# A change to a kernel

A Trainium2 kernel in raw Bass. Each change is traced through the code before it is run; then its result is given, and at the end why.

## The inputs

From the reference program:

~~~python
kernel_name = 'mk_xattn_ffn_d1_seqx_r4_1aa149'
~~~

The reference program's inputs, by name, type and shape:

~~~text
x: float32 [16, 100, 512]
ctx_2048: float32 [16, 361, 512]
mask_BxS2_bk0: bool [16, 361]
L0_xattn_norm_w: float32 [512]
L0_xattn_wq: float32 [512, 512]
L0_xattn_wk: float32 [512, 512]
L0_xattn_wv: float32 [512, 512]
L0_xattn_wo: float32 [512, 512]
L0_xattn_wg: float32 [512, 512]
L0_ffn_in_gamma: float32 [512]
L0_ffn_in_beta: float32 [512]
L0_ffn_agg_w: float32 [512, 512]
L0_ffn_agg_b: float32 [512]
L0_ffn_pn_gamma: float32 [512]
L0_ffn_pn_beta: float32 [512]
L0_ffn_d1_w: float32 [512, 2048]
L0_ffn_d1_b: float32 [2048]
L0_ffn_d2_w: float32 [2048, 512]
L0_ffn_d2_b: float32 [512]
L0_ffn_bc_w: float32 [512, 512]
L0_ffn_bc_b: float32 [512]
L0_ffn_gate_w: float32 [512, 512]
L0_ffn_gate_b: float32 [512]
L0_ffn_out_gamma: float32 [512]
L0_ffn_out_beta: float32 [512]
~~~

## The kernel

This version passes the check below. Parts that the changes do not touch are left out, as marked.

~~~python
from contextlib import ExitStack
import concourse.bass as bass
from concourse import mybir
F32 = mybir.dt.float32
F32R = mybir.dt.float32r
BF16 = mybir.dt.bfloat16
I32 = mybir.dt.int32
ALU = mybir.AluOpType
ACT = mybir.ActivationFunctionType
AX_X = mybir.AxisListType.X
B, L, D, M = 16, 100, 512, 361
NH, HD = 16, 32
P = 128
KD = D // P
GB = 4
NG = B // GB
GL = GB * L
F = 2048
FJ = F // D
FS = F // P
STEPS = 4
TAIL = M // 4
HEAD_ROWS = M - TAIL
SCALE = float(HD) ** -0.5
EPS_LN, EPS_IN = 1e-5, 1e-6
# ... lines 26 to 33 left out
        self.units = 8
        self.lots = GB if full else 1
        self.group_units = self.units * self.lots
        self.lot_keys = self.keys * (1 if full else GB)
        self.chunks = [(c, min(P, self.keys - c)) for c in range(0, self.keys, P)]
        self.v_tiles = len(self.chunks) if full else GB
# ... lines 40 to 46 left out
def xattn_ffn(nc, a):
    ctx = ExitStack()
    with ctx:
        def sb(name, shape, dt=F32):
            return ctx.enter_context(nc.sbuf_tensor(name, shape, dt))
        def sem(name):
            return ctx.enter_context(nc.semaphore(name))
        def parts_at(names, at):
            out = []
            for name, n in names:
                out.append(nc.alloc_sbuf_tensor_at(name, [P, KD, n], F32R, offset=at, align_bytes=32))
                at += KD * n * 4
            return out
        x = sb("x", [L, B, D])
        at_w = nc.sbuf_base
# ... lines 62 to 71 left out
        c_arena = sb("c_arena", [P, 2888])
# ... lines 73 to 84 left out
        ident = sb("ident", [P, P])
        pick = sb("pick", [P, B])
        ones = sb("ones", [1, B])
# ... lines 88 to 101 left out
        rstd1 = sb("rstd1", [L, B])
# ... lines 103 to 115 left out
        agg, bc = (o_arena[:, i * KD * D:(i + 1) * KD * D].rearrange("p (k n) -> p k n", k=KD) for i in range(2))
        wq_h, wq_l, wg_h, wg_l = parts_at([("wq_h", D), ("wq_l", D), ("wg_h", D), ("wg_l", D)], at_w)
# ... lines 118 to 123 stand in the diff
                 "wo": (stage, wo_h, wo_l, False), "fg": (stage, fg_h, fg_l, False)}
        d1 = w_arena[:, :].rearrange("p (k n) -> p k n", k=KD)
# ... lines 126 to 128 left out
        d2 = kv_arena[:, :].rearrange("p (k n) -> p k n", k=FS)
# ... lines 130 to 134 left out
        probs = [c_arena[0:L, KD * M + i * UNIT:KD * M + (i + 1) * UNIT] for i in range(2)]
        hid = parts = c_arena[:, 0:D]
        z_t = c_arena[:, D:D + FS * B]
        thought = c_arena[0:B, 800:800 + D]
# ... lines 139 to 145 stand in the diff
        norm_w, in_gamma, in_beta, gate_b, bc_b = (vecs[:, i, :] for i in range(5))
        pn_gamma, pn_beta = (pn_vecs[:, i, :] for i in range(2))
        ps_s = ctx.enter_context(nc.psum_tensor("ps_s", [P, 2, 512], F32))
        ps_pt = ctx.enter_context(nc.psum_tensor("ps_pt", [P, 2, 512], F32))
# ... lines 150 to 155 stand in the diff
        w_loaded = {n: sem(f"{n}_loaded") for n in ("wq", "wk", "wg", "wv", "wo", "fg", "agg", "bc", "d1", "d2")}
        last_row_loaded, bias_row_loaded = sem("last_row_loaded"), sem("bias_row_loaded")
        stored = [sem(f"stored{s}") for s in range(GB)]
        warmed = sem("warmed")
        filled, zeroed, hid_zeroed, bias_made, picks_made, flag_step, flag_set, half_made = (
            sem(n) for n in ("filled", "zeroed", "hid_zeroed", "bias_made", "picks_made", "flag_step", "flag_set",
                             "half_made"))
        high_made = {n: sem(f"{n}_high_made") for n in ("wq", "wg", "wo", "fg")}
        low_made = {n: sem(f"{n}_low_made") for n in ("wq", "wg", "wo", "fg")}
        st_made, mv_made, var_ready, rstd_ready, norm_ready = (
            sem(n) for n in ("st_made", "mv_made", "var_ready", "rstd_ready", "norm_ready"))
        xt_done, xt_high, xt_kept, back1_done = (sem(n) for n in ("xt_done", "xt_high", "xt_kept", "back1_done"))
        done = {k: sem(f"{k}_done") for k in ("q", "k", "v", "g", "o", "fg")}
        kept = {k: sem(f"{k}_kept") for k in ("q", "k", "v", "g", "o", "fg")}
        scored, maxed, shifted, raised, summed, inverted, weighted, divided, turned, turn_kept, mixed_v, mix_high, mix_kept = (
            sem(n) for n in ("scored", "maxed", "shifted", "raised", "summed", "inverted", "weighted", "divided",
                             "turned", "turn_kept", "mixed_v", "mix_high", "mix_kept"))
        x1_ready, st1_made, mv1_made, mean1_ready, var1_ready, rstd1_ready = (
            sem(n) for n in ("x1_ready", "st1_made", "mv1_made", "mean1_ready", "var1_ready", "rstd1_ready"))
        norm2_ready, tr2_done, tr2_high, tr2_used = (
# ... lines 176 to 186 stand in the diff
             "o_eps_added", "o_rstd_ready", "o_scaled", "x_biased", "out_ready"))
        tail, full = Geometry(False), Geometry(True)
# ... lines 189 to 198 stand in the diff
            if geo.full:
                r = slice(64 * (u % 2), 64 * (u % 2) + 64)
                return att[r, u // 2, b * L:(b + 1) * L], ps_pv[r, 0:L]
            t = 2 * (u % 2)
            return att[:, t:t + 2, b * L:(b + 1) * L], ps_pv[:, 0:2 * L].rearrange("p (k n) -> p k n", k=2)
# ... lines 204 to 208 left out
        def is_first(g):
            return isinstance(g, int) and g == 0
# ... lines 211 to 218 left out
        passed = {n: sem(f"{n}_passed") for n in ("pe", "act", "dve", "pool")}
        def wait_apart(name, eng, signal, value):
            eng.wait_ge(signal, value)
            eng.sem_inc(passed[name], 1)
# ... lines 223 to 231 left out
        def _(sp):
# ... lines 233 to 235 left out
            def load_w(name, dst):
                sp.dma_start(dst, a[name]).then_inc(w_loaded[name], 16)
            def load_ctx(geo, i):
                src = a["ctx_full"] if geo.full else a["ctx_tail"]
                sp.dma_start(ctx_t[:, 0:KD * geo.lot_keys],
                             src[bass.ds(i, 1)].rearrange("a p n -> p (a n)")).then_inc(ctx_loaded, 16)
            def load_mask_row(geo):
                src = a["mask_row_full"] if geo.full else a["mask_row_tail"]
                sp.dma_start(mask_row[:, 0:NG * geo.keys], src).then_inc(mask_row_loaded, 16)
            def load_rest():
# ... lines 246 to 248 left out
                for dst, name in ((pick, "pick"), (pn_vecs, "pn_vecs"), (d1b, "d1b")):
                    sp.dma_start(dst[:], a[name]).then_inc(row_loaded, 16)
                for dst, name in ((gamma_row, "out_gamma"), (beta_row, "out_beta")):
                    sp.dma_start(dst[:, :], a[name].to_broadcast([L, D])).then_inc(row_loaded, 16)
                sp.wait_ge(low_made["wg"], KD)
                load_w("wo", stage[:, :, :])
            sp.dma_start(mask_any[:, :], a["mask"][:, 0:HEAD_ROWS]).then_inc(mask_loaded, 16)
            load_w("wk", wk)
            def attend(geo):
                load_ctx(geo, 0)
                load_x(0, GB, x_first_loaded)
                sp.dma_start(ident[:, :], a["ident"]).then_inc(const_loaded, 16)
                sp.dma_start(vecs[:, :, :], a["vecs"]).then_inc(const_loaded, 16)
                load_w("wq", wq_raw)
                load_mask_row(geo)
                load_rest()
                with sp.Fori(1, NG * geo.lots) as i:
                    sp.wait_ge(done["v"], geo.v_tiles * i)
# ... lines 267 to 277 stand in the diff
            for dst, name in ((agg_b, "agg_b"), (d2_b, "d2_b")):
# ... lines 279 to 285 stand in the diff
                    sp.wait_ge(out_ready, GB * g + s + 1)
                    sp.dma_start(a["out"][bass.ds(GB * g + s, 1)].rearrange("b l d -> l (b d)"),
                                 final[:, s, :]).then_inc(stored[s], 16)
            for s in range(GB):
                sp.wait_ge(stored[s], 16 * NG)
        @block.tensor
        def _(pe):
            mm_uses = []
# ... lines 294 to 297 left out
            def project(kind, count, rows, cols, mats, need=()):
                use = len(mm_uses)
                bank = ps_mm[use % 2]
                if use >= 2:
                    kind2, count2 = mm_uses[use - 2]
                    pe.wait_ge(kept[kind2], count2)
# ... lines 304 to 307 left out
                mm.then_inc(done[kind], 1)
                mm_uses.append((kind, count))
            def turn_x(n, b, after=None):
                if b:
                    pe.wait_ge(xt_kept, GB * n + b)
                elif after is not None:
                    pe.wait_ge(x1_ready, GB * after + GB)
# ... lines 315 to 341 left out
            def scores(geo, g, lot, u):
# ... lines 343 to 351 left out
                for k in range(2):
# ... lines 353 to 356 left out
                    bias = mask_bias[:, bass.ds(g * geo.keys, geo.keys)]
                    if geo.bank_heads > 1:
                        bias = bias.unsqueeze(1).to_broadcast([GB, geo.bank_heads, geo.keys])
# ... lines 360 to 375 left out
            def mix_values(geo, g, lot, u):
# ... lines 377 to 381 left out
                pe.wait_ge(kept["v"], geo.v_tiles * i + (geo.v_tiles if geo.full else geo.batch(lot, u) + 1))
# ... lines 383 to 392 left out
                mm.then_inc(mixed_v, 1)
            def turn_back(g, b, bank=ps_tr):
                if b and bank is ps_tr:
                    pe.wait_ge(x1_ready, GB * g + b)
                pe.wait_ge(kept["o"], KD * g + KD)
# ... lines 398 to 407 stand in the diff
                for k in range(KD):
                    t = pe.transpose(x2_bank(s, b)[:, k * L:(k + 1) * L], normed[:, b % 2, k * P:(k + 1) * P],
                                     ident[0:L, 0:L])
                t.then_inc(tr2_done, 1)
            def gate(s, m):
                project("fg", KD * s + m + 1, P, GL, in_parts(fg_h, fg_l, *x2_parts(s), m),
                        [(low_made["fg"], KD), (tr2_used, GB * s + GB)])
            def tail_part():
# ... lines 416 to 423 left out
                def body(g, last):
                    mm_uses[:] = [("q", KD - 1), ("q", KD)] if is_first(g) else [("o", KD * g - 1), ("o", KD * g)]
                    for u in range(tail.units):
# ... lines 427 to 429 left out
                        if u < GB:
                            project_v(tail, g, u)
                            if not is_first(g):
                                turn_back(g - 1, u)
                        else:
# ... lines 435 to 440 stand in the diff
                        project_k(tail, n, 0)
                        turn_x(n, 1)
# ... lines 443 to 449 left out
                        project_k(tail, n, 3)
                        mix_values(tail, g, 0, 7)
# ... lines 452 to 476 stand in the diff
            def full_part():
                pe.wait_ge(bias_made, 1)
                pe.wait_ge(picks_made, 1)
                with pe.Fori(0, NG) as g:
# ... lines 481 to 500 left out
                    pe.wait_ge(mix_kept, full.group_units * g + full.group_units)
                    for m in range(KD):
                        project_o(g, m)
                    for b in range(GB):
# ... lines 505 to 512 stand in the diff
            pe.wait_ge(filled, 3)
            def turn_thought(i):
# ... lines 515 to 518 left out
            def think(s, n, half):
# ... lines 520 to 536 left out
                pe.wait_ge(hid_ready, s + 1)
                for i in range(KD):
                    for j in range(FJ):
                        mm = pe.matmul(ps_s[32 * j:32 * j + 32, 1, :], hid_t[:, KD * i + j, :], d2[:, KD * j + i, :],
                                       start=(i == 0), stop=(i == KD - 1))
                mm.then_inc(down_done, 1)
# ... lines 543 to 558 stand in the diff
            pe.wait_ge(bias_row_loaded, 32)
# ... lines 560 to 575 stand in the diff
            pe.wait_ge(w_loaded["bc"], 16)
            pe.wait_ge(tht_ready, STEPS + 2)
# ... lines 578 to 580 left out
            pe.wait_ge(up_kept, STEPS + 1)
            for m in range(KD):
                mm = pe.matmul(ps_pv[:, m * B:(m + 1) * B], hid[:, m * P:(m + 1) * P], pick[:, :], start=True,
                               stop=True)
            mm.then_inc(bc_done, 1)
# ... lines 586 to 595 stand in the diff
        def _(act):
            act.wait_ge(filled, 3)
            act.activation(warm[:, 0:1], ones[:, 0:1], ACT.Exp).then_inc(warmed, 1)
            def split_high(name, k, values_made=None):
                raw, high, _, scaled = split[name]
                act.wait_ge(w_loaded[name], 16)
                if scaled:
                    act.wait_ge(const_loaded, 32)
                    c = act.activation(high[:, k, :], raw[:, k, :], ACT.Copy, scale=norm_w[:, k:k + 1])
                else:
                    if values_made:
                        act.wait_ge(done["v"], values_made)
                    c = act.activation(high[:, k, :], raw[:, k, :], ACT.Copy)
                c.then_inc(high_made[name], 1)
            def keep_x_high(n, b):
                act.wait_ge(xt_done, GB * n + b + 1)
                act.activation(x_h[:, :, b * L:(b + 1) * L], ps_tr[:, 0:GL].rearrange("p (k n) -> p k n", k=KD),
                               ACT.Copy).then_inc(xt_high, 1)
            def keep_x2(s, b):
                act.wait_ge(tr2_done, GB * s + b + 1)
                act.activation(x2_parts(s)[0][:, :, b * L:(b + 1) * L],
                               x2_bank(s, b)[:, 0:GL].rearrange("p (k n) -> p k n", k=KD), ACT.Copy
                               ).then_inc(tr2_high, 1)
            def keep_gate(s, m):
                act.wait_ge(done["fg"], KD * s + m + 1)
                act.activation(gates[:, bass.ds(s, 1), m, :].rearrange("p a n -> p (a n)"), ps_mm[m % 2][:, 0:GL],
                               ACT.Tanh, bias=half_gate_b[:, m:m + 1], scale=0.5).then_inc(kept["fg"], 1)
            def keep_q(n, m):
                act.wait_ge(done["q"], KD * n + m + 1)
                act.activation(q_t[:, m, :], ps_mm[m % 2][:, 0:GL], ACT.Copy).then_inc(kept["q"], 1)
# ... lines 626 to 649 left out
            def keep_turned(geo, g, lot, u):
# ... lines 651 to 658 left out
                else:
                    dst = probs_t[0:TAIL, :].rearrange("p (k n) -> p k n", k=2)
                    act.activation(dst, ps_pt[0:TAIL, :, 0:4 * L], ACT.Copy).then_inc(turn_kept, 1)
            def keep_mixed(geo, g, lot, u):
                unit = geo.group_units * g + geo.units * lot + u
                b = geo.batch(lot, u)
                act.wait_ge(mixed_v, unit + 1)
                dst, src = mixed_view(geo, u, b, att_h)
                act.activation(dst, src, ACT.Copy).then_inc(mix_high, 1)
            def tail_part():
# ... lines 669 to 678 left out
                def body(g, last):
                    for u in range(tail.units):
# ... lines 681 to 687 left out
                        if u >= 2:
                            keep_mixed(tail, g, 0, u - 2)
# ... lines 690 to 710 stand in the diff
                    keep_x_high(n, 1)
                    keep_turned(tail, g, 0, 6)
                    keep_k(tail, n, 1, ps_mm[1])
# ... lines 714 to 723 left out
            def full_part():
# ... lines 725 to 728 left out
                with act.Fori(0, NG) as g:
# ... lines 730 to 736 left out
                    for lot in range(GB):
# ... lines 738 to 748 left out
                        for u in (6, 7):
                            keep_turned(full, g, lot, u)
# ... lines 751 to 768 stand in the diff
                act.wait_ge(up_done, s + 1)
                act.activation(hid, ps_s[:, 0, :], ACT.Copy).then_inc(up_kept, 1)
                if half == 0:
                    keep_x2(n, 1)
                act.wait_ge(z_ready, s + 1)
                act.activation(hid_t[:, :, 0:B], z_t.rearrange("p (f b) -> p f b", f=FS),
                               ACT.Gelu).then_inc(hid_ready, 1)
                if half == 0:
                    keep_x2(n, 2)
                act.wait_ge(down_done, s + 1)
# ... lines 779 to 784 stand in the diff
                for half in range(2):
                    think(2 * i + half, i + 2, half)
            act.wait_ge(up_done, STEPS + 1)
# ... lines 788 to 809 stand in the diff
            dve.memset(flag_a[:, :], 0.0).then_inc(flag_step, 1)
# ... lines 811 to 826 left out
            def variance(g):
                dve.wait_ge(mv_made, GB * g + GB)
                dve.tensor_scalar(vr[:, :].unsqueeze(2), mv[:, :, 1:2],
                                  1.0 + EPS_IN, EPS_LN * EPS_IN, ALU.mult, ALU.add).then_inc(var_ready, 1)
            def normalise(g, b):
                if b >= 2:
                    dve.wait_ge(xt_done, GB * g + b - 1)
                if b == 0:
                    dve.wait_ge(rstd_ready, g + 1)
                i = GB * g + b
                dve.tensor_scalar(normed[:, b % 2, :], x[:, bass.ds(i, 1), :].rearrange("p a n -> p (a n)"),
                                  mv[:, b, 0:1], rstd[:, b:b + 1],
                                  ALU.subtract, ALU.mult).then_inc(norm_ready, 1)
            def keep_x(g, b):
                dve.wait_ge(xt_high, GB * g + b + 1)
                cols = slice(b * L, (b + 1) * L)
                dve.tensor_tensor(x_l[:, :, cols], ps_tr[:, 0:GL].rearrange("p (k n) -> p k n", k=KD),
                                  x_h[:, :, cols].bitcast(F32), ALU.subtract).then_inc(xt_kept, 1)
            def split_low(name, k):
                raw, high, low, scaled = split[name]
                dve.wait_ge(high_made[name], k + 1)
                if scaled:
                    c = dve.scalar_tensor_tensor(out=low[:, k, :], in0=raw[:, k, :], scalar=norm_w[:, k:k + 1],
                                                 in1=high[:, k, :].bitcast(F32), op0=ALU.mult, op1=ALU.subtract)
                else:
                    c = dve.tensor_tensor(low[:, k, :], raw[:, k, :], high[:, k, :].bitcast(F32), ALU.subtract)
                c.then_inc(low_made[name], 1)
            def keep_mixed_low(geo, g, lot, u):
                dve.wait_ge(mix_high, geo.group_units * g + geo.units * lot + u + 1)
                b = geo.batch(lot, u)
                dst, src = mixed_view(geo, u, b, att_l)
                dve.tensor_tensor(dst, src, mixed_view(geo, u, b, att_h)[0].bitcast(F32), ALU.subtract
                                  ).then_inc(mix_kept, 1)
# ... lines 860 to 894 left out
            def invert_sum(geo, g, lot, u):
                unit = geo.group_units * g + geo.units * lot + u
                dve.wait_ge(raised, unit + 1)
                sm, inv, mx = (per_head(t, geo, u) for t in (row_sum, row_inv, row_max))
                dve.tensor_reduce(sm.rearrange("p (k h) -> p k h", k=2), probs_view(geo, u), AX_X,
                                  ALU.add).then_inc(summed, 1)
                dve.wait_ge(summed, unit + 1)
                dve.reciprocal(inv, sm).then_inc(inverted, 1)
                dve.wait_ge(inverted, unit + 1)
                dve.scalar_tensor_tensor(out=inv, in0=mx, scalar=ALIVE, in1=inv, op0=ALU.is_gt,
                                         op1=ALU.mult).then_inc(weighted, 1)
# ... lines 906 to 911 left out
            def add_to_x(g, b, bank):
                i = GB * g + b
                dve.wait_ge(back1_done, i + 1)
                row = x[:, bass.ds(i, 1), :].rearrange("p a n -> p (a n)")
                dve.scalar_tensor_tensor(out=row, in0=bank[0:L, :], scalar=0.5, in1=row, op0=ALU.mult,
                                         op1=ALU.add).then_inc(x1_ready, 1)
            def statistics1(g, b):
                i = GB * g + b
                row = x[:, bass.ds(i, 1), :].rearrange("p a n -> p (a n)")
# ... lines 921 to 933 left out
            def normalise2(s, b):
                if b >= 2:
                    dve.wait_ge(tr2_done, GB * s + b - 1)
                if b == 0:
                    dve.wait_ge(rstd1_ready, s + 1)
                i = GB * s + b
                dve.tensor_scalar(normed[:, b % 2, :], x[:, bass.ds(i, 1), :].rearrange("p a n -> p (a n)"),
                                  mean1[:, bass.ds(i, 1)], rstd1[:, bass.ds(i, 1)],
                                  ALU.subtract, ALU.mult).then_inc(norm2_ready, 1)
            def keep_x2_low(s, b):
                dve.wait_ge(tr2_high, GB * s + b + 1)
                cols = slice(b * L, (b + 1) * L)
                high, low = x2_parts(s)
                dve.tensor_tensor(low[:, :, cols], x2_bank(s, b)[:, 0:GL].rearrange("p (k n) -> p k n", k=KD),
                                  high[:, :, cols].bitcast(F32), ALU.subtract).then_inc(tr2_used, 1)
# ... lines 949 to 951 left out
            def tail_part():
# ... lines 953 to 965 left out
                def body(g, last):
                    n = g + 1
                    for u in range(tail.units):
                        subtract_max(tail, g, 0, u)
                        if u >= 3:
                            keep_mixed_low(tail, g, 0, u - 3)
                        if u >= 1:
                            invert_sum(tail, g, 0, u - 1)
# ... lines 974 to 981 stand in the diff
                            if not last:
                                statistics(n, u)
                            if not is_first(g):
# ... lines 985 to 1003 stand in the diff
                        for b, bank in enumerate((ps_tr, ps_pt[:, 0, :], ps_pt[:, 1, :], ps_s[:, 0, :])):
# ... lines 1005 to 1008 left out
            def full_part():
# ... lines 1010 to 1013 left out
                def body(g, last):
# ... lines 1015 to 1030 left out
                    if not last:
                        for b in range(GB):
# ... lines 1033 to 1045 stand in the diff
                wait_apart("dve", dve, th_st_made, i + 1)
                dve.bn_aggr(th_mv[:, :], th_st[:, :]).then_inc(th_mv_made, 1)
                dve.wait_ge(th_mv_made, i + 1)
                dve.tensor_scalar(th_var[:, :], th_mv[:, 1:2], scale, eps, ALU.mult, ALU.add).then_inc(th_var_ready, 1)
            def normalise_thought(src, i):
                dve.wait_ge(th_rstd_ready, i + 1)
                dve.tensor_scalar(th_norm, src, th_mv[:, 0:1], th_rstd[:, 0:1], ALU.subtract,
                                  ALU.mult).then_inc(th_normed, 1)
            def scale_thought(i, gamma, beta):
                dve.wait_ge(tht_done, i + 1)
                dve.tensor_tensor(th_t0[:, :, :], ps_pt[:, 1, 0:KD * B].rearrange("p (k n) -> p k n", k=KD),
                                  gamma.unsqueeze(2).to_broadcast([P, KD, B]), ALU.mult).then_inc(tht_scaled, 1)
# ... lines 1058 to 1080 stand in the diff
                if half == 0:
                    normalise2(n, 1)
                    keep_x2_low(n, 0)
                    normalise2(n, 2)
                dve.wait_ge(upt_done, s + 1)
                dve.tensor_tensor(z_t.rearrange("p (i j b) -> p i j b", i=KD, j=FJ),
                                  ps_pt[:, 0, :].rearrange("p (i j b) -> p i j b", i=KD, j=FJ)[:, :, :, 0:B],
                                  d1b[:, :, :].unsqueeze(3).to_broadcast([P, KD, FJ, B]), ALU.add).then_inc(z_ready, 1)
                if half == 0:
                    keep_x2_low(n, 1)
# ... lines 1091 to 1098 stand in the diff
            dve.wait_ge(tht_done, STEPS + 2)
            dve.tensor_copy(th_t[:, :, 0:B], ps_pt[:, 1, 0:KD * B].rearrange("p (k n) -> p k n", k=KD)
                            ).then_inc(tht_ready, 1)
            dve.wait_ge(bc_done, 1)
            for m in range(KD):
                dve.tensor_scalar(bc_half[:, m, :], ps_pv[:, m * B:(m + 1) * B], bc_b[:, m:m + 1], 0.5, ALU.add,
                                  ALU.mult).then_inc(bc_ready, 1)
            dve.wait_ge(bc_ready, KD)
            dve.wait_ge(kept["fg"], KD * NG)
            def finish(g, s):
# ... lines 1109 to 1111 left out
                dve.scalar_tensor_tensor(out=final[:, s, :], in0=final[:, s, :], scalar=o_rstd[:, s:s + 1],
                                         in1=x[:, bass.ds(i, 1), :].rearrange("p a n -> p (a n)"), op0=ALU.mult,
                                         op1=ALU.add).then_inc(out_ready, 1)
            def output(g, s):
# ... lines 1116 to 1122 stand in the diff
                dve.wait_ge(o_ready, i + 1)
                dve.tensor_scalar(o_minus[:, s:s + 1], o_sum[:, s:s + 1], -1.0 / D, None, ALU.mult
                                  ).then_inc(o_minus_ready, 1)
                dve.tensor_scalar(o_mean[:, s:s + 1], o_sum[:, s:s + 1], -float(D) ** -1.5, None, ALU.mult
# ... lines 1127 to 1130 left out
                dve.scalar_tensor_tensor(out=final[:, s, :], in0=mixed[:, s, :], scalar=o_minus[:, s:s + 1],
                                         in1=gamma_row[:, :], op0=ALU.add, op1=ALU.mult).then_inc(o_scaled, 1)
            each_out(dve, output)
            finish(NG - 1, GB - 2)
            finish(NG - 1, GB - 1)
        @block.gpsimd
        def _(pool):
# ... lines 1138 to 1143 stand in the diff
            def rstd1_of(g):
                pool.wait_ge(var1_ready, g + 1)
                pool.tensor_tensor(rstd1[:, bass.ds(GB * g, GB)], vr1[:, bass.ds(GB * g, GB)], minus_half[:, 0:GB],
                                   ALU.pow).then_inc(rstd1_ready, 1)
            def divide(geo, g, lot, u):
# ... lines 1149 to 1152 left out
                pool.tensor_tensor(w, w, inv, ALU.mult).then_inc(divided, 1)
# ... lines 1154 to 1156 left out
            pool.tensor_scalar(half_gate_b[:, :], gate_b, 0.5, None, ALU.mult).then_inc(half_made, 1)
            def tail_part():
                def body(g, last):
                    for u in range(tail.units):
                        if u == GB + 1 and not last:
                            rstd_of(g + 1)
# ... lines 1163 to 1168 stand in the diff
            def full_part():
                def body(g, last):
                    for lot in range(GB):
                        for u in range(full.units):
                            divide(full, g, lot, u)
                    rstd1_of(g)
# ... lines 1175 to 1180 stand in the diff
            pool.memset(hid_t, 0.0).then_inc(hid_zeroed, 1)
            def thought_rstd(i):
# ... lines 1183 to 1188 left out
            def out_stage(g, s):
                i = GB * g + s
                row = x[:, bass.ds(i, 1), :].rearrange("p a n -> p (a n)")
                wait_apart("pool", pool, o_ready, i + 1)
                pool.tensor_tensor(row, row, beta_row[:, :], ALU.add).then_inc(x_biased, 1)
# ... lines 1194 to 1200 left out
def kernel(**inputs):
# ... lines 1202 to 1215 left out
    last = ctx_t[:, :, :, HEAD_ROWS:].reshape(KD, P, NG, GB, TAIL)
# ... lines 1217 to 1247 left out
~~~

## The check

Each version is built for the chip and then run in the instruction-level simulator with its race detector on. The run must end, and the outputs must be finite and agree with the reference within bounds. A version can fail by a data race, a semaphore race, a deadlock, NaN or inf, wrong values, a read of memory that it has not written, or a refusal by the build. The simulator fills memory that was never written with NaN and refuses most reads of bytes that still belong to an earlier tile.

## Change 1, to the kernel above

~~~diff
--- before.py
+++ after.py
@@ -118,6 +118,7 @@
         wo_h, wo_l = parts_at([("wo_h", D), ("wo_l", D)], at_o)
         fg_h, fg_l = parts_at([("fg_h", D), ("fg_l", D)], at_kv)
         x_h, x_l = parts_at([("x_h", GL), ("x_l", GL)], at_t + 2 * KD * GL * 4)
+        x2a_h, x2a_l = parts_at([("x2a_h", GL), ("x2a_l", GL)], at_w)
         att_h, att_l = parts_at([("att_h", GL), ("att_l", GL)], at_a)
         wq_raw = a_arena[:, 0:KD * D].rearrange("p (k n) -> p k n", k=KD)
         split = {"wq": (wq_raw, wq_h, wq_l, True), "wg": (stage, wg_h, wg_l, True),
@@ -139,7 +140,7 @@
         hid_t = c_arena[:, 800 + D:800 + D + FS * 32].rearrange("p (f n) -> p f n", f=FS)
         last_row, th_norm = stage[0:B, 0, :], stage[0:B, 1, :]
         agg_b, d2_b = stage[0:1, 2, :], stage[0:1, 3, :]
-        lift = c_arena[:, 0:2 * KD * L].rearrange("p (s k n) -> p s k n", s=2, k=KD)
+        lift = c_arena[:, 0:GB * KD * L].rearrange("p (s k n) -> p s k n", s=GB, k=KD)
         mixed = kv_arena[0:L, 0:GB * D].rearrange("p (s n) -> p s n", s=GB)
         final = kv_arena[0:L, GB * D:2 * GB * D].rearrange("p (s n) -> p s n", s=GB)
         squares = kv_arena[0:L, 2 * GB * D:3 * GB * D].rearrange("p (s n) -> p s n", s=GB)
@@ -150,6 +151,7 @@
         ps_mm = [ctx.enter_context(nc.psum_tensor(f"ps_mm{i}", [P, 512], F32)) for i in range(2)]
         ps_pv = ctx.enter_context(nc.psum_tensor("ps_pv", [P, 512], F32))
         ps_tr = ctx.enter_context(nc.psum_tensor("ps_tr", [P, 512], F32))
+        back_bank = [ps_mm[0], ps_mm[1], ps_tr, ps_pt[:, 0, :]]
         x_first_loaded, x_rest_loaded, ctx_loaded, const_loaded, mask_loaded, mask_row_loaded, row_loaded = (
             sem(n) for n in ("x_first_loaded", "x_rest_loaded", "ctx_loaded", "const_loaded", "mask_loaded",
                              "mask_row_loaded", "row_loaded"))
@@ -176,11 +178,12 @@
             sem(n) for n in ("norm2_ready", "tr2_done", "tr2_high", "tr2_used"))
         th_ready, th_st_made, th_mv_made, th_var_ready, th_rstd_ready, th_normed = (
             sem(n) for n in ("th_ready", "th_st_made", "th_mv_made", "th_var_ready", "th_rstd_ready", "th_normed"))
+        th_kept = sem("th_kept")
         (tht_done, tht_scaled, tht_ready, up_done, up_kept, upt_done, z_ready, hid_ready, down_done,
-         down_kept, sum_done) = (sem(n) for n in (
+         down_kept) = (sem(n) for n in (
              "tht_done", "tht_scaled", "tht_ready", "up_done", "up_kept", "upt_done", "z_ready",
-             "hid_ready", "down_done", "down_kept", "sum_done"))
-        agg_done, bc_done, bc_ready = sem("agg_done"), sem("bc_done"), sem("bc_ready")
+             "hid_ready", "down_done", "down_kept"))
+        bc_done, bc_ready = sem("bc_done"), sem("bc_ready")
         (lifted, back_done, o_ready, o_minus_ready, o_mean_ready, o_var_ready, o_eps_added, o_rstd_ready,
          o_scaled, x_biased, out_ready) = (sem(n) for n in (
              "lifted", "back_done", "o_ready", "o_minus_ready", "o_mean_ready", "o_var_ready",
@@ -189,10 +192,12 @@
         def first_splits(u):
             return {0: [("wg", 0)], 1: [("wg", 1)], 2: [("wg", 2), ("wg", 3)],
                     5: [("wo", 0)], 6: [("wo", 1), ("wo", 2)], 7: [("wo", 3)]}.get(u, [])
+        def fg_splits(u):
+            return {4: [0, 1], 5: [2], 6: [3]}.get(u, [])
         def x2_parts(s):
-            return (x_h, x_l) if is_first(s) else (att_h, att_l)
+            return ((x2a_h, x2a_l), (x_h, x_l))[s] if isinstance(s, int) else (att_h, att_l)
         def x2_bank(s, b):
-            return ps_tr if b % 2 == 0 else ps_mm[1]
+            return ps_tr if isinstance(s, int) or b % 2 == 0 else ps_mm[1]
         def gates_of(g, s):
             return gates[:, bass.ds(g, 1), :, s * L:(s + 1) * L].rearrange("p a k n -> p (a k) n")
         def mixed_view(geo, u, b, att):
@@ -267,11 +272,10 @@
                     load_ctx(geo, i)
                 sp.wait_ge(low_made["wo"], KD)
                 load_w("fg", stage[:, :, :])
-                sp.wait_ge(done["g"], KD * NG)
-                load_w("d1", d1)
-                sp.wait_ge(mixed_v, geo.group_units * NG)
-                sp.dma_start(d2[:, 0:KD, :], a["d2"][:, 0:KD, :]).then_inc(w_loaded["d2"], 16)
             branch(sp, lambda: attend(tail), lambda: attend(full))
+            sp.wait_ge(done["g"], KD * NG)
+            sp.wait_ge(done["fg"], KD)
+            load_w("d1", d1)
             sp.wait_ge(done["o"], KD * NG)
             load_w("agg", agg)
             sp.wait_ge(low_made["fg"], KD)
@@ -279,7 +283,7 @@
                 sp.dma_start(dst, a[name]).then_inc(bias_row_loaded, 16)
             sp.wait_ge(x1_ready, B)
             sp.dma_start(last_row, x[L - 1:L, :, :]).then_inc(last_row_loaded, 16)
-            sp.dma_start(d2[:, KD:FS, :], a["d2"][:, KD:FS, :]).then_inc(w_loaded["d2"], 16)
+            load_w("d2", d2)
             load_w("bc", bc)
             with sp.Fori(0, NG) as g:
                 for s in range(GB):
@@ -398,10 +402,12 @@
                 for k in range(KD):
                     t = pe.transpose(bank[0:L, k * P:(k + 1) * P], gate_t[:, k, b * L:(b + 1) * L], ident[:, :])
                 t.then_inc(back1_done, 1)
-            def turn_x2(s, b, last_use=None):
-                if b == 1:
-                    kind, count = last_use or ("fg", KD * s)
-                    pe.wait_ge(kept[kind], count)
+            def turn_x2(s, b):
+                if isinstance(s, int):
+                    if s or b:
+                        pe.wait_ge(tr2_used, GB * s + b)
+                elif b == 1:
+                    pe.wait_ge(kept["fg"], KD * s)
                 elif b >= 2:
                     pe.wait_ge(tr2_used, GB * s + b - 1)
                 pe.wait_ge(norm2_ready, GB * s + b + 1)
@@ -435,6 +441,10 @@
                             project_g(g, u - GB)
                         if u >= 2:
                             mix_values(tail, g, 0, u - 2)
+                        if last and u >= GB:
+                            if u == GB:
+                                pe.wait_ge(x1_ready, GB * g)
+                            turn_x2(0, u - GB)
                     n = g + 1
                     if not last:
                         turn_x(n, 0, None if is_first(g) else g - 1)
@@ -452,25 +462,24 @@
                         for m in range(KD):
                             project_q(n, m)
                     else:
-                        pe.wait_ge(x1_ready, GB * g)
-                        turn_x2(0, 0)
-                        turn_x2(0, 1, mm_uses[-1])
+                        gate(0, 0)
+                        turn_x2(1, 0)
                         turn_probs(tail, g, 0, 6)
-                        turn_x2(0, 2)
                         mix_values(tail, g, 0, 6)
-                        turn_x2(0, 3)
+                        gate(0, 1)
+                        turn_x2(1, 1)
                         turn_probs(tail, g, 0, 7)
-                        gate(0, 0)
+                        gate(0, 2)
+                        turn_x2(1, 2)
                         mix_values(tail, g, 0, 7)
-                        gate(0, 1)
+                        gate(0, 3)
+                        turn_x2(1, 3)
                     pe.wait_ge(mix_kept, tail.units * g + tail.units)
                     for m in range(KD):
                         project_o(g, m)
                     if last:
                         for b, bank in enumerate((ps_tr, ps_pt[:, 0, :], ps_pt[:, 1, :], ps_s[:, 0, :])):
                             turn_back(g, b, bank)
-                        gate(0, 2)
-                        gate(0, 3)
                 pe.wait_ge(bias_made, 1)
                 pe.wait_ge(picks_made, 1)
                 each_group(pe, body)
@@ -505,8 +514,9 @@
                         turn_back(g, b)
                     pe.wait_ge(x1_ready, GB * g + GB)
                 mm_uses[:] = [("o", KD * NG - 1), ("o", KD * NG)]
-                for b in range(GB):
-                    turn_x2(0, b, mm_uses[-1])
+                for s in range(2):
+                    for b in range(GB):
+                        turn_x2(s, b)
                 for m in range(KD):
                     gate(0, m)
             branch(pe, tail_part, full_part)
@@ -543,16 +553,15 @@
                 if half == 0:
                     turn_x2(n, 3)
                 pe.matmul(ps_pv[0:B, :], ones[:, :], d2_b, start=True, stop=False)
+                pe.wait_ge(th_kept, s + 1)
+                pe.matmul(ps_pv[0:B, :], ident[0:B, 0:B], thought, start=False, stop=False)
                 pe.wait_ge(down_kept, s + 1)
-                pe.matmul(ps_pv[0:B, :], pick[:, :], parts, start=False, stop=True).then_inc(sum_done, 1)
+                pe.matmul(ps_pv[0:B, :], pick[:, :], parts, start=False, stop=True).then_inc(th_ready, 1)
                 mm_uses[:] = [("fg", KD * n + 2 * half - 1), ("fg", KD * n + 2 * half)]
                 gate(n, 2 * half)
                 gate(n, 2 * half + 1)
-            for b in range(GB):
-                turn_x2(1, b)
-            mm_uses[:] = [("fg", KD - 1), ("fg", KD)]
-            gate(1, 0)
-            gate(1, 1)
+            for m in range(KD - 1):
+                gate(1, m)
             turn_thought(0)
             pe.wait_ge(w_loaded["agg"], 16)
             pe.wait_ge(row_loaded, 16 * 5)
@@ -560,16 +569,15 @@
             pe.wait_ge(tht_ready, 1)
             for k in range(KD):
                 pe.matmul(ps_pv[0:B, :], th_t[:, k, 0:B], agg[:, k, :], start=(k == 0), stop=False)
-            pe.matmul(ps_pv[0:B, :], ones[:, :], agg_b, start=False, stop=True).then_inc(agg_done, 1)
-            gate(1, 2)
-            gate(1, 3)
+            pe.matmul(ps_pv[0:B, :], ones[:, :], agg_b, start=False, stop=True).then_inc(th_ready, 1)
+            gate(1, KD - 1)
             pe.wait_ge(w_loaded["d1"], 16)
-            pe.wait_ge(w_loaded["d2"], 32)
+            pe.wait_ge(w_loaded["d2"], 16)
             pe.wait_ge(hid_zeroed, 1)
             with pe.Fori(0, STEPS // 2) as i:
                 for half in range(2):
                     think(2 * i + half, i + 2, half)
-            pe.wait_ge(th_ready, STEPS + 1)
+            pe.wait_ge(th_kept, STEPS + 1)
             for k in range(KD):
                 t = pe.transpose(ps_pt[:, 1, k * B:(k + 1) * B], thought[:, k * P:(k + 1) * P], ident[0:B, 0:B])
             t.then_inc(tht_done, 1)
@@ -586,10 +594,10 @@
             def back(g, s):
                 i = GB * g + s
                 pe.wait_ge(lifted, i + 1)
-                if s >= 2 or not isinstance(g, int) or g:
-                    pe.wait_ge(o_ready, i - 1)
+                if not is_first(g):
+                    pe.wait_ge(o_ready, i - GB + 1)
                 for k in range(KD):
-                    t = pe.transpose(ps_mm[s % 2][0:L, k * P:(k + 1) * P], lift[:, s % 2, k, :], ident[:, :])
+                    t = pe.transpose(back_bank[s][0:L, k * P:(k + 1) * P], lift[:, s, k, :], ident[:, :])
                 t.then_inc(back_done, 1)
             each_out(pe, back)
         @block.scalar
@@ -690,21 +698,24 @@
                         if is_first(g):
                             for name, k in first_splits(u):
                                 split_high(name, k)
-                        if u >= GB and last:
-                            split_high("fg", u - GB, tail.v_tiles * NG)
+                        if last and u >= GB:
+                            keep_x2(0, u - GB)
+                            for k in fg_splits(u):
+                                split_high("fg", k, tail.v_tiles * NG)
                     n = g + 1
                     if last:
-                        keep_x2(0, 0)
-                        keep_x2(0, 1)
+                        keep_gate(0, 0)
+                        keep_x2(1, 0)
                         keep_turned(tail, g, 0, 6)
-                        keep_x2(0, 2)
                         keep_mixed(tail, g, 0, 6)
-                        keep_x2(0, 3)
+                        keep_gate(0, 1)
+                        keep_x2(1, 1)
                         keep_turned(tail, g, 0, 7)
-                        keep_gate(0, 0)
+                        keep_gate(0, 2)
+                        keep_x2(1, 2)
                         keep_mixed(tail, g, 0, 7)
-                        for m in range(1, KD):
-                            keep_gate(0, m)
+                        keep_gate(0, 3)
+                        keep_x2(1, 3)
                         return
                     keep_x_high(n, 0)
                     keep_k(tail, n, 0, ps_mm[0])
@@ -751,18 +762,21 @@
                             keep_mixed(full, g, lot, u)
                 for k in range(KD):
                     split_high("fg", k, full.v_tiles * NG * GB)
-                for b in range(GB):
-                    keep_x2(0, b)
+                for s in range(2):
+                    for b in range(GB):
+                        keep_x2(s, b)
                 for m in range(KD):
                     keep_gate(0, m)
             act.wait_ge(half_made, 1)
             branch(act, tail_part, full_part)
-            for b in range(GB):
-                keep_x2(1, b)
-            for m in range(KD):
+            for m in range(KD - 1):
                 keep_gate(1, m)
+            def keep_thought(i):
+                act.wait_ge(th_ready, i + 1)
+                act.activation(thought, ps_pv[0:B, :], ACT.Copy).then_inc(th_kept, 1)
+            keep_thought(0)
+            keep_gate(1, KD - 1)
             def think(s, n, half):
-                act.wait_ge(th_ready, s + 1)
                 act.activation(warm[:, 1:2], ones[:, 0:1], ACT.Gelu).then_inc(warmed, 1)
                 if half == 0:
                     keep_x2(n, 0)
@@ -779,6 +793,7 @@
                 act.activation(parts, ps_s[:, 1, :], ACT.Copy).then_inc(down_kept, 1)
                 if half == 0:
                     keep_x2(n, 3)
+                keep_thought(s + 1)
                 keep_gate(n, 2 * half)
                 keep_gate(n, 2 * half + 1)
             with act.Fori(0, STEPS // 2) as i:
@@ -788,22 +803,23 @@
             act.activation(hid, ps_s[:, 0, :], ACT.Copy).then_inc(up_kept, 1)
             def raise_gate(g, s):
                 i = GB * g + s
-                if not (is_first(g) and s < 2):
-                    act.wait_ge(back_done, i - 1)
+                if not is_first(g):
+                    act.wait_ge(back_done, i - GB + 1)
                 for k in range(KD):
                     row = bc_half[:, k, bass.ds(i, 1)]
-                    c = act.activation(lift[:, s % 2, k, :], gates_of(g, s)[:, k, :], ACT.Identity, bias=row,
+                    c = act.activation(lift[:, s, k, :], gates_of(g, s)[:, k, :], ACT.Identity, bias=row,
                                        scale=row)
                 c.then_inc(lifted, 1)
             def measure_out(g, s):
                 i = GB * g + s
-                if not (isinstance(g, int) and i == NG * GB - 1):
-                    raise_gate(g + (s + 1) // GB, (s + 1) % GB)
+                if not (isinstance(g, int) and i >= NG * GB - 2):
+                    raise_gate(g + (s + 2) // GB, (s + 2) % GB)
                 act.wait_ge(o_mean_ready, i + 1)
                 act.activation(squares[:, s, :], mixed[:, s, :], ACT.Square, bias=o_mean[:, s:s + 1],
                                scale=float(D) ** -0.5, accum_out=o_var[:, s:s + 1]).then_inc(o_var_ready, 1)
             act.wait_ge(bc_ready, KD)
             raise_gate(0, 0)
+            raise_gate(0, 1)
             each_out(act, measure_out)
         @block.vector
         def _(dve):
@@ -974,8 +990,8 @@
                         if is_first(g):
                             for name, k in first_splits(u):
                                 split_low(name, k)
-                        if u >= GB and last:
-                            split_low("fg", u - GB)
+                        if last and u >= GB:
+                            keep_x2_low(0, u - GB)
                         if u < GB:
                             if not is_first(g):
                                 add_to_x(g - 1, u, ps_tr)
@@ -985,19 +1001,32 @@
                                 statistics1(g - 1, u)
                         if u == GB and not last:
                             variance(n)
-                        prepare, keep, i = (normalise2, keep_x2_low, 0) if last else (normalise, keep_x, n)
-                        if u >= tail.units - 2:
-                            prepare(i, u - tail.units + 2)
+                        if last and u >= GB - 1:
+                            normalise2((u - GB + 1) // GB, (u - GB + 1) % GB)
+                        if not last and u >= tail.units - 2:
+                            normalise(n, u - tail.units + 2)
                     keep_mixed_low(tail, g, 0, 5)
-                    keep(i, 0)
-                    invert_sum(tail, g, 0, 7)
-                    prepare(i, 2)
-                    keep(i, 1)
-                    keep_mixed_low(tail, g, 0, 6)
-                    prepare(i, 3)
-                    keep(i, 2)
-                    keep(i, 3)
-                    keep_mixed_low(tail, g, 0, 7)
+                    if last:
+                        normalise2(1, 1)
+                        invert_sum(tail, g, 0, 7)
+                        keep_x2_low(1, 0)
+                        keep_mixed_low(tail, g, 0, 6)
+                        normalise2(1, 2)
+                        keep_x2_low(1, 1)
+                        normalise2(1, 3)
+                        keep_x2_low(1, 2)
+                        keep_mixed_low(tail, g, 0, 7)
+                        keep_x2_low(1, 3)
+                    else:
+                        keep_x(n, 0)
+                        invert_sum(tail, g, 0, 7)
+                        normalise(n, 2)
+                        keep_x(n, 1)
+                        keep_mixed_low(tail, g, 0, 6)
+                        normalise(n, 3)
+                        keep_x(n, 2)
+                        keep_x(n, 3)
+                        keep_mixed_low(tail, g, 0, 7)
                     for m in range(KD):
                         gate_output(g, m)
                     if last:
@@ -1033,13 +1062,10 @@
                             statistics(g + 1, b)
                         variance(g + 1)
                 each_group(dve, body)
-                for k in range(KD):
-                    split_low("fg", k)
-                for b in range(GB):
-                    normalise2(0, b)
-                    if b:
-                        keep_x2_low(0, b - 1)
-                keep_x2_low(0, GB - 1)
+                for s in range(2):
+                    for b in range(GB):
+                        normalise2(s, b)
+                        keep_x2_low(s, b)
             branch(dve, tail_part, full_part)
             def measure(src, i, scale, eps):
                 dve.bn_stats(th_st[:, :], src).then_inc(th_st_made, 1)
@@ -1058,23 +1084,16 @@
                 dve.wait_ge(tht_scaled, i + 1)
                 dve.tensor_tensor(th_t[:, :, 0:B], th_t0[:, :, :], beta.unsqueeze(2).to_broadcast([P, KD, B]),
                                   ALU.add).then_inc(tht_ready, 1)
-            for b in range(GB):
-                normalise2(1, b)
-                if b:
-                    keep_x2_low(1, b - 1)
-            keep_x2_low(1, GB - 1)
             dve.wait_ge(last_row_loaded, 16)
             measure(last_row, 0, 1.0 + EPS_IN, EPS_LN * EPS_IN)
             normalise_thought(last_row, 0)
             dve.wait_ge(filled, 3)
             dve.wait_ge(row_loaded, 16 * 5)
             scale_thought(0, in_gamma, in_beta)
-            dve.wait_ge(agg_done, 1)
-            dve.tensor_copy(thought, ps_pv[0:B, :]).then_inc(th_ready, 1)
             def think(s, n, half):
                 wait_apart("dve", dve, th_ready, s + 1)
-                measure(thought, s + 1, 1.0, EPS_IN)
-                normalise_thought(thought, s + 1)
+                measure(ps_pv[0:B, :], s + 1, 1.0, EPS_IN)
+                normalise_thought(ps_pv[0:B, :], s + 1)
                 if half == 0:
                     normalise2(n, 0)
                 scale_thought(s + 1, pn_gamma, pn_beta)
@@ -1091,8 +1110,6 @@
                     normalise2(n, 3)
                     keep_x2_low(n, 2)
                     keep_x2_low(n, 3)
-                dve.wait_ge(sum_done, s + 1)
-                dve.tensor_tensor(thought, ps_pv[0:B, :], thought, ALU.add).then_inc(th_ready, 1)
             with dve.Fori(0, STEPS // 2) as i:
                 for half in range(2):
                     think(2 * i + half, i + 2, half)
@@ -1116,7 +1133,7 @@
                 i = GB * g + s
                 dve.wait_ge(back_done, i + 1)
                 dve.scalar_tensor_tensor(out=mixed[:, s, :], in0=x[:, bass.ds(i, 1), :].rearrange("p a n -> p (a n)"),
-                                         scalar=rstd1[:, bass.ds(i, 1)], in1=ps_mm[s % 2][0:L, :], op0=ALU.mult,
+                                         scalar=rstd1[:, bass.ds(i, 1)], in1=back_bank[s][0:L, :], op0=ALU.mult,
                                          op1=ALU.add, accum_out=o_sum[:, s:s + 1]).then_inc(o_ready, 1)
                 if not (is_first(g) and s < 2):
                     finish(g if s >= 2 else g - 1, (s - 2) % GB)
@@ -1138,6 +1155,11 @@
             for dst, v in ((ones, 1.0), (minus_half, -0.5), (th_t, 0.0)):
                 pool.memset(dst[:], v).then_inc(filled, 1)
             pool.wait_ge(filled, 3)
+            def split_fg_low(k):
+                raw, high, low, _ = split["fg"]
+                pool.wait_ge(high_made["fg"], k + 1)
+                pool.tensor_tensor(low[:, k, :], raw[:, k, :], high[:, k, :].bitcast(F32), ALU.subtract
+                                   ).then_inc(low_made["fg"], 1)
             def rstd_of(g):
                 pool.wait_ge(var_ready, g + 1)
                 pool.tensor_tensor(rstd[:, :], vr[:, :], minus_half[:, 0:GB], ALU.pow).then_inc(rstd_ready, 1)
@@ -1163,6 +1185,9 @@
                         divide(tail, g, 0, u)
                         if u == GB - 1 and not is_first(g):
                             rstd1_of(g - 1)
+                        if last:
+                            for k in fg_splits(u + 1):
+                                split_fg_low(k)
                     if last:
                         rstd1_of(g)
                 each_group(pool, body)
@@ -1175,6 +1200,8 @@
                     if not last:
                         rstd_of(g + 1)
                 each_group(pool, body)
+                for k in range(KD):
+                    split_fg_low(k)
             branch(pool, tail_part, full_part)
             branch(pool, lambda: pool.wait_ge(turned, tail.group_units * NG),
                    lambda: pool.wait_ge(turned, full.group_units * NG))
~~~

### Trace

1. The diff, hunk by hunk.
- `x2a_h, x2a_l` are new, at `at_w`, over `wq_h`/`wq_l`.
- `lift` grows to 4 slots, `c_arena` columns 0:1600.
- `back_bank` = `ps_mm[0]`, `ps_mm[1]`, `ps_tr`, `ps_pt[:, 0, :]`.
- `th_kept` is new; `sum_done` and `agg_done` go.
- `fg_splits`; `x2_parts(0)` = x2a, `x2_parts(1)` = `x_h/x_l`; `x2_bank` is `ps_tr` for integer s.
- SP: `d1` loads after the branch; `d2` loads in one DMA.
- PE: `turn_x2` waits; groups 0 and 1 are turned inside the branches; an identity matmul adds `thought`; PE increments `th_ready`; `back` uses 4 banks.
- ACT: `keep_x2` order; `keep_thought` copies `ps_pv[0:B, :]` to `thought`; `raise_gate` runs two ahead.
- DVE: `normalise2`/`keep_x2_low` order; `split_low("fg")` goes; `measure` and `normalise_thought` read `ps_pv[0:B, :]`; `output` reads `back_bank[s]`.
- Pool: `split_fg_low`.

2. Space and names. `x2a_h` takes 4·400·4 = 6400 bytes, both parts 12800; `wq_h` is 8192 bytes, so they cover `wq_h` and part of `wq_l`. Is `wq` still read? `project_q(n, m)` runs only under `if not last`. The first write, `keep_x2(0, 0)`, waits on `tr2_done` 1, from a transpose in the last group; the Trainium skill, "PSUM — Partial Sum Buffer", states that matmuls complete in program order. ACT writes `x2a_h` and DVE `x2a_l` before `gate(0, m)`, which needs `tr2_used` ≥ 4. `d1` overwrites these bytes only after `sp.wait_ge(done["fg"], KD)`, the four group-0 gates.

3. `ps_tr` in the last tail group (g = 3). `turn_back(2, u)` writes it for u = 0..3. At u = 4, `pe.wait_ge(x1_ready, GB * g)` = 12 covers `add_to_x(2, 3)`. `turn_x2(0, b)` waits `tr2_used` ≥ b, and `turn_x2(1, b)` waits ≥ 4..7. ACT reads after `tr2_done`, DVE after `tr2_high`, so the readers take turns. `turn_back(3, 0, ps_tr)` has no printed wait on `tr2_used` 8. It waits `kept["o"]` ≥ 16; on DVE `gate_output` follows `keep_x2_low(1, 3)`, but its body is left out.

4. `normalise2` in that group: u = 3..7 gives (0,0), (0,1), (0,2), (0,3), (1,0). Does (1,0) overwrite `normed[:, 0]` under transpose (0,2)? It waits only on `rstd1_ready` 2. Earlier in DVE's queue `keep_x2_low(0, 2)` at u = 6 waited `tr2_high` ≥ 3, which follows `tr2_done` 3. (1,1) follows `keep_x2_low(0, 3)` likewise. (1,2) and (1,3) wait `tr2_done` ≥ 5 and 6. Slot reuse is covered.

5. The `fg` split. ACT splits k = 0,1 at u = 4, k = 2 at u = 5, k = 3 at u = 6. Pool uses `fg_splits(u + 1)`: k = 0,1 after `divide(3)`, k = 2 after `divide(4)`, k = 3 after `divide(5)`. Can this cycle? ACT at u = 4 needs `keep_mixed(2)` and `keep_x2(0, 0)`; PE reaches `turn_x2(0, 0)` after `mix_values(2)`, which needs `divide` of unit 2, already issued. The same offset holds for u = 5 and 6, as far as the printed lines go; lines 427-429 and 681-687 are left out. All operands are SBUF, as Pool requires. Whether Pool may write a float32r tile the Trainium skill does not say. `low_made["fg"]` reaches 4 with one incrementer.

6. Counts. `th_ready`: 1 from the `agg_b` matmul, then s + 2 in `think(s)`, 5 at the end. `th_kept`: 1 from `keep_thought(0)`, s + 2 from `keep_thought(s + 1)`, 5 at the end, matching `pe.wait_ge(th_kept, STEPS + 1)`. `w_loaded["d2"]` is now one DMA and the wait is 16. `d2` in `kv_arena` loads after `x1_ready` 16; whether it overlaps `fg_h/fg_l` at `at_kv` depends on lines left out.

7. Who reads `ps_pv[0:B, :]` after `th_ready` = 1? ACT:
`act.wait_ge(th_ready, i + 1)`
`act.activation(thought, ps_pv[0:B, :], ACT.Copy).then_inc(th_kept, 1)`
DVE in `think(0)`:
`wait_apart("dve", dve, th_ready, s + 1)`
`measure(ps_pv[0:B, :], s + 1, 1.0, EPS_IN)`, whose first instruction is `bn_stats` on that source.
Both wait for the value 1 from the same matmul. Both read partitions 0..15, all 512 columns: one bank, quadrant 0.

8. Does anything order the two reads? `wait_apart` waits on `th_ready` and increments `passed["dve"]`; no printed ACT line waits on that. DVE's preceding waits are `last_row_loaded`, `th_st_made`, `th_mv_made`, `th_rstd_ready`, `filled`, `row_loaded`, `tht_done`, `tht_scaled`, all at counts met before the `agg` matmuls end. `th_kept` is waited on by PE alone. ACT's preceding waits are `done["fg"]` 5..7, met before that matmul. Both engines are released by one increment. `normalise_thought` reads the bank again after `th_rstd_ready` from Pool, also with no ACT edge. The Trainium skill, "PSUM — Partial Sum Buffer", states that a ScalarE read and a VectorE read of one bank and quadrant at the same time raise a collision and return mostly wrong data. The pattern repeats at `th_ready` 2, 3 and 4; at 5 only ACT reads. This is an unordered pair of PSUM accesses.

9. The next write of `ps_pv`, the `d2_b` matmul with `start=True`, is issued before `pe.wait_ge(th_kept, s + 1)`. Does it overwrite the bank under `keep_thought(s)`? PE first passes `pe.wait_ge(hid_ready, s + 1)`, incremented by ACT's Gelu, which stands later in ACT's strict FIFO than `keep_thought(s)`. DVE's reads precede `z_ready`, on which that Gelu waits. Ordered through the queues.

10. The sum: `d2_b` + `thought` (16×16 identity, M = 16) + `pick`ᵀ`parts`, one start, same quadrant and columns; the value equals the old DVE add. `keep_thought(s + 1)` rewrites `thought` after `th_ready` s + 2, which follows the identity matmul. In the tail path the first write of `thought` (columns 800:1312) also meets the old `probs` bytes; it follows `th_ready` 1, after all attention matmuls.

11. Output stage. `lift` 0:1600 now covers `thought` and part of `hid_t` (from 1312). `raise_gate(0, 0)` follows `bc_ready` 4, after `bc_done`, after every PE read there. `raise_gate` for i ≥ 4 waits `back_done` ≥ i − 3, the transpose of i − 4 in the same slot; `back` waits `o_ready` ≥ i − 3 for its bank. Two raises up front plus i = 0..13 give 16, provided `each_out` passes an integer last g; it is left out. `raise_gate(i + 2)` needs only `back_done` i − 1, so no cycle forms. `ps_tr` and `ps_pt[:, 0]` were last read by DVE before `bc_ready`.

12. Weighing. Steps 2, 4, 6 and 9 to 11 close on printed lines; steps 3 and 5 rest partly on omitted lines and show no fault. Step 8 stands: ACT's `keep_thought(0)` and DVE's `bn_stats` read the `ps_pv` bank with no ordering, released by the same increment on every schedule, first at `th_ready` = 1. The uncertainty is whether the detector reports two reads as a conflict, and whether the build accepts Pool's float32r write. The forecast is a PSUM bank conflict.

Verdict before the run: it fails with a data race (chance of passing: 24 in 100).

### Result

The version failed with a data race.

~~~text
PsumBankConflict: PSUM bank conflict (core 0): DVE READ(ps_pv) and the earlier Activation READ(ps_pv) both use PSUM bank 6, partitions 0-31, and nothing orders them: the earlier instruction is Activation instruction #257 and engine DVE is only synchronized with Activation instructions through #254.
Prior Instruction I-4690 : ACT Activation wait:S[th_ready]>=1 out=[dt.float32@c_arena_set+800:[[2888, 16], [1, 512]]] in=[dt.float32@ps_pv_set:[[512, 16], [1, 512]], 0, 1, 0] func=ActivationFunctionType.Copy  update:S[th_kept]++1
Current Instruction I-7626 : DVE BNStats out=[dt.float32@th_st_set:[[6, 16], [1, 6]]] in=[dt.float32@ps_pv_set:[[512, 16], [1, 512]]]  update:S[th_st_made]++1
~~~

## Trying a fix

Step 8 found it. `DVE READ(ps_pv)` is the `BNStats` of `measure` and `Activation READ(ps_pv)` #257 is `keep_thought(0)`, while DVE knows Activation only through #254. DVE must wait for `th_kept`; that orders `normalise_thought` too, and all four `think` steps.

~~~diff
--- before.py
+++ after.py
@@ -1092,5 +1092,5 @@
             scale_thought(0, in_gamma, in_beta)
             def think(s, n, half):
-                wait_apart("dve", dve, th_ready, s + 1)
+                wait_apart("dve", dve, th_kept, s + 1)
                 measure(ps_pv[0:B, :], s + 1, 1.0, EPS_IN)
                 normalise_thought(ps_pv[0:B, :], s + 1)
~~~

`th_kept` at s + 1 follows ACT's copy, which follows the matmul's `th_ready`, so both DVE reads get an order. The next `th_kept` increment comes after `z_ready`, `hid_ready` and the next matmul, hence after DVE's wait; `keep_thought(s)` needs no result of `think(s)`, so no cycle forms. The risk is a second fault that the first hid, in the output stage with four banks or in the other branch. Chance of passing: 80 in 100.

The patched version passed the check.

The run confirms that the single wait removes the reported conflict; the patched version was not run on a chip. It cures the fault: ACT's copy now ends before either DVE read of `ps_pv` starts. The order added is one that the two readers needed. It gives up the start of `bn_stats` directly after the matmul, beside the copy. DVE still reads PSUM, and the rest of the change stays. The run tested no other hunk alone.

## Why change 1 failed

The deciding rule stands in the message and in the Trainium skill, "PSUM — Partial Sum Buffer": two engines must not use one bank and 32-partition quadrant at once, reads against reads included. In the kernel before the change DVE alone read the thought out of `ps_pv`, and `measure` read `thought` in SBUF. A chip would be harmed (not run): that page reports a collision error and mostly wrong data for overlapping ScalarE and VectorE reads, and one increment releases both here.

The trace in hindsight. Steps 7 and 8 decided it. Step 10 holds one false statement: `thought` (columns 800:1312) does not meet the old `probs` bytes, which start at column `KD * M` = 1444. Step 12 overstates when it counts steps 2, 6 and 11 as closed on printed lines; for step 2, the query projections of the full branch and the place of `w_arena` are left out. Neither bears on the verdict. Steps 2, 3, 5, 6 and 11 rested partly on left-out lines; the patched version keeps those parts unchanged, so those of them that the run executed pass the simulator check, which settles nothing about the chip or about a branch that the run did not take. The results settle both doubts of step 12: the detector reports two reads of one bank as a conflict, and the build accepts Pool's float32r write. The trace named no second fault, and the run of the patched version showed none.

To carry over. When a change adds or moves a reader of a PSUM bank to another engine, list every engine that reads or writes that bank and quadrant. Accesses by two different engines need an order between them, direct or through other waits, even when both only read; a wait of each for the same matmul gives none.
